# A change to a kernel

A Trainium2 kernel in raw Bass. Each change is traced through the code before it is run; then its result is given, and at the end why.

## The inputs

From the reference program:

~~~python
kernel_name = 'mk_audio_tower_d1_tok_audfeat768_r4_405c2b'
~~~

The reference program's inputs, by name, type and shape:

~~~text
x: float32 [4, 1024, 192]
L0_tok_w_dw: float32 [192, 1, 7]
L0_tok_b_dw: float32 [192]
L0_tok_w_pw: float32 [192, 192, 1]
L0_tok_b_pw: float32 [192]
L0_tok_gamma: float32 [192]
L0_tok_beta: float32 [192]
L0_attn_Wq: float32 [192, 192]
L0_attn_Wk: float32 [192, 192]
L0_attn_Wv: float32 [192, 192]
L0_attn_Wo: float32 [192, 192]
L0_ffn_Wg: float32 [192, 8]
L0_ffn_bg: float32 [8]
L0_ffn_W1: float32 [8, 192, 768]
L0_ffn_b1: float32 [8, 768]
L0_ffn_W2: float32 [8, 768, 192]
L0_ffn_b2: float32 [8, 192]
L0_ffn_Wv: float32 [192]
L0_ffn_bv: float32 []
L0_ffn_Wm: float32 [192]
L0_ffn_bm: float32 []
L0_ffn_Wo: float32 [2, 192]
L0_ffn_bo: float32 [192]
L0_ffn_bk_scale: float32 []
~~~

## The kernel

This version passes the check below. Parts that the changes do not touch are left out, as marked.

~~~python
from contextlib import ExitStack
import concourse.bass as bass
from concourse import mybir
P = 128
F32 = mybir.dt.float32
I32 = mybir.dt.int32
BF16 = mybir.dt.bfloat16
ALU = mybir.AluOpType
ACT = mybir.ActivationFunctionType
AX = mybir.AxisListType.X
B, S, D = 4, 1024, 192
DC = D // 2
DL = D - 128
TAPS = 7
HALO = TAPS // 2
N = S // 2
NT = N // P
TT = B * NT
NC = D // 2 + 1
NS = D // 2 - 1
NF = NT // 2
QT = N // 4
HEADS, HD = 12, 16
QUAD = 32
# ... lines 25 to 44 stand in the diff
SLOT_TILES = TT + E - 1
EARLY = TT - NT
SURE = -(-(EARLY * P - E * (P - 1)) // P)
PASSES = (slice(0, EARLY), slice(EARLY, TT))
# ... lines 49 to 51 left out
GR = 4
SL = LCH // GR
LEVELS = CH.bit_length() - 1
# ... lines 55 to 64 left out
        self.eng, self.sem, self.count = eng, sem, 0
# ... lines 66 to 77 left out
def build(nc, t):
    with ExitStack() as ctx:
        def sb(name, shape, dt=F32):
            return ctx.enter_context(nc.sbuf_tensor(name, shape, dt))
# ... lines 82 to 95 stand in the diff
        wpw = sb("wpw", [P, 2, D])
# ... lines 97 to 106 stand in the diff
        sel = sb("sel", [P, NT, P])
        pref = sb("pref", [P, HG * HC4])
# ... lines 109 to 113 left out
        wgm = sb("wgm", [DC + 1, 2, E + 1])
        w1a = sb("w1a", [P, E * HID])
# ... lines 116 to 119 left out
        at = 2 * NF * N
        xin = w2[:, at:at + 2 * (S + 2 * HALO)].rearrange("p (c n) -> p c n", c=2)
        at += 2 * (S + 2 * HALO)
        even, odd = (w2[:, at + 2 * P * i:at + 2 * P * i + 2 * P].rearrange("p (h n) -> p h n", h=2) for i in range(2))
        at += 4 * P
        even_s, odd_s = (w2[:, at + P * i:at + P * i + P] for i in range(2))
        at += 2 * P
        assert at <= E * HC * D
        def of_parity(ap, h):
            return ap.rearrange("p (n four) -> p n four", four=4)[:, :, 2 * h:2 * h + 2]
        def in_pairs(ap):
# ... lines 131 to 147 stand in the diff
        gh = sb("gh", [P, NF, D + NC])
        y = sb("y", [P, NT, D])
# ... lines 150 to 170 stand in the diff
        h_all = sb("h_all", [P, TT, D])
        x2_all = sb("x2_all", [P, TT, ROW])
# ... lines 173 to 196 left out
        at = 2 * 2 * P
# ... lines 198 to 230 left out
        lane_q = x2T[0:B * CH, 0, 2 * P:2 * P + 4]
        mask_q = x2T[0:B * CH, 1, 0:P].rearrange("p (q l) -> p q l", q=4)
        by_q = x2T[0:B * CH, 1, P:3 * P].rearrange("p (k q l) -> p k q l", k=2, q=4)
        f_rows = xp[:].rearrange("p k l g c -> p (k l g c)")[:, 0:P]
        sums_of = [ring[0][:, 0, :], ring[0][:, 1, :], ring[1][:, 0, :], ring[1][:, 1, :],
                   att[0], att[1], att[2], misc]
        scan_tab = xn[:].rearrange("p t d -> p (t d)")[:, 0:LEVELS * P + LEVELS * 16 + B * CH + P]
        shift = [scan_tab[:, P * i:P * i + P] for i in range(LEVELS)]
        unit = [scan_tab[:, LEVELS * P + 16 * i:LEVELS * P + 16 * i + 16] for i in range(LEVELS)]
        flip = scan_tab[:, LEVELS * (P + 16):LEVELS * (P + 16) + B * CH]
# ... lines 241 to 247 stand in the diff
        own_lane = [ap[:].rearrange("p e t -> p (e t)") for ap in (incl, excl)]
        own_value = [key[:].rearrange("p t e -> p (t e)")[:, LCH * i:LCH * i + LCH] for i in range(2)]
        assert 2 * B * CH == E * TT
        v_lanes = ffn_dram[0:B * N, D:D + 1].rearrange("(c l) one -> c (l one)", l=LCH)
        sc_dram = dram("scores_linear", (B * N,))
# ... lines 253 to 259 left out
        conv_done = sem("conv_done")
# ... lines 261 to 264 left out
        gh_zeroed, gh_copied = sem("gh_zeroed"), sem("gh_copied")
        row_done = sem("token_dft_done")
# ... lines 267 to 280 stand in the diff
        s_done = sem("scores_done")
        sq_done = sem("squared")
        p_ready = sem("weights_ready")
        av_done = sem("weights_used")
        ot_copied = sem("attention_sums_copied")
        tok_done = sem("attention_by_token")
        o_ready = sem("attention_normalised")
        back_done, back_copied = sem("attention_turned_back"), sem("attention_turned_back_copied")
        wo_done = sem("attention_projected")
# ... lines 290 to 303 left out
        s_w1a, s_w1b, s_w2 = sem("w1a_loaded"), sem("w1b_loaded"), sem("w2_loaded")
# ... lines 305 to 321 left out
        feat_ready, rows_done, rows_copied = sem("features_ready"), sem("features_in_rows"), sem("feature_rows_copied")
        ft_done, out_ready = sem("feature_terms_done"), sem("output_ready")
# ... lines 324 to 330 stand in the diff
               (b1t, "b1t")]
        TILE_PAIRS = (SLOT_TILES - 1) // 2
        LAST_PAIR = TILE_PAIRS - 1
        assert SLOT_TILES % 2 == 1
        IN_DRAM = SLOT_TILES - 2
        assert SURE == 5 and SURE % 2 == 1
# ... lines 337 to 350 left out
        def store_out(eng, odd):
            for i in range(2):
                for b in range(odd, B, 2):
                    eng.wait_ge(out_ready, B * i + b + 1)
                    first = NT * b + 2 * i
                    eng.dma_start(t["out"][P * first:P * first + 2 * P, :].rearrange("(n p) d -> p n d", p=P),
                                  h_all[:, first:first + 2, :]).then_inc(s_out, 16)
        @block.sync
        def _(sp):
            def load(dst, name, s):
                sp.dma_start(dst if isinstance(dst, bass.AP) else dst[:], t[name]).then_inc(s, 16)
            def load_x(b):
                if b > 0:
                    sp.wait_ge(tap_sums_done, min(b, 2))
                    sp.wait_ge(conv_done, 2 * b)
                sp.dma_start(xin[:, 0, HALO:HALO + S], t["x"][b, 0:P, :]).then_inc(s_x, 16)
                for h in range(2):
                    first = HALO - 2 * h
                    sp.dma_start(xin[rows_of(h), 1, first:first + S], t["x"][b, P:D, :]).then_inc(s_x, 16)
            load_x(0)
            for dst, name in FRONT:
                load(dst, name, s_wf)
            for dst, name in ATTN:
                load(dst, name, s_wa)
            load_x(1)
            def front(b):
# ... lines 377 to 423 stand in the diff
            load(scan_tab, "scan_tab", s_scan)
            def load_slots(i, slot):
                sp.dma_start(xs[slot][:, 0:D], xs_dram[bass.ds(i * P, P), 0:D]).then_inc(s_xs[slot], 16)
                sp.dma_start(xs[slot][:, D:2 * P], xs_dram[bass.ds(i * P, P), P:D]).then_inc(s_xs[slot], 16)
            def load_meta(part, first, last):
                sp.dma_start(meta[:, first:last, :], xs_dram[P * first:P * last, D:ROW].rearrange(
                    "(t p) k -> p t k", p=P)).then_inc(s_meta[part], 16)
# ... lines 431 to 443 left out
            sp.wait_ge(conv_done, 2 * B)
            sp.wait_ge(pw_done, 2 * B)
            sp.dma_start(wide[:], sc_dram[None, :].to_broadcast([P, B * N])).then_inc(s_sc_in, 16)
# ... lines 447 to 455 left out
            sp.dma_start(x2T[0:B * CH, 0, 0:2 * P + 4], t["row_tab"]).then_inc(s_rows, 16)
# ... lines 457 to 471 left out
        def _(pool):
            minus_one = pool.to_reg(-1.0)
            nc.gpsimd.memset(idle[:], 0.0).then_inc(idle_zeroed, 1)
            nc.gpsimd.memset(xin[:, :, 0:HALO - 2], 0.0).then_inc(pool_step, 1)
            nc.gpsimd.memset(xin[:, 0, HALO - 2:HALO], 0.0).then_inc(pool_step, 1)
            nc.gpsimd.memset(xin[:, :, HALO + S:], 0.0).then_inc(zeroed, 1)
            nc.gpsimd.memset(va[:], 0.0).then_inc(pool_step, 1)
            pool.wait_ge(pool_step, 3)
            nc.gpsimd.memset(va[:, :, :, HD:HD + 1], 1.0).then_inc(zeroed, 1)
            def front(b):
                pass
            def project(b):
                pass
# ... lines 485 to 492 stand in the diff
            for n, tiles in enumerate(PASSES):
                pool.wait_ge(x2_ready, (B - 1, B)[n])
# ... lines 495 to 509 left out
        def _(act):
            def front(b):
# ... lines 512 to 516 left out
                nc.scalar.activation(gh[0:1, 0, D:D + NC], ring[1][0:1, 1, 0:NC], ACT.Copy).then_inc(gh_copied, 1)
                act.wait_ge(col_done, 2 * b + 2)
                nc.scalar.activation(gh[:, :, 0:D], ring[0][:, :, 0:D], ACT.Copy).then_inc(gh_copied, 1)
                act.wait_ge(row_done, b + 1)
                if b > 0:
                    act.wait_ge(xn_ready, b)
                    act.wait_ge(xt_done, 2 * b)
                nc.scalar.activation(y[:, 0:2, 0:NC], ring4[1][:, 0:2, NS:D], ACT.Copy).then_inc(a_copied, 1)
                nc.scalar.activation(xn[:, 0:2, 0:NS], ring4[1][:, 0:2, 0:NS], ACT.Copy).then_inc(a_copied, 1)
            def attend(b):
                if b == B - 1:
                    for done in range(B - 1):
                        turned(done)
# ... lines 530 to 581 stand in the diff
                act.wait_ge(pre_done, b + 1)
                nc.scalar.activation(pref[0:NT, :], misc[0:NT, 2 * P:2 * P + HG * HC4], ACT.Copy
                                     ).then_inc(pre_copied, 1)
            for dst, name in CONV:
                act.dma_start(dst[:], t[name]).then_inc(s_wc, 16)
# ... lines 587 to 589 left out
            def copy_taps(n):
                act.wait_ge(tap_sums_done, n + 1)
                nc.scalar.activation(conv_s, att[n], ACT.Identity, bias=vec2[:, 0, 1:2]).then_inc(tap_sums_copied, 1)
            copy_taps(0)
            def exponents(n):
                act.wait_ge(nd_ready, n + 1)
# ... lines 596 to 609 stand in the diff
                act.wait_ge(xst_done, i + 1)
                ahead(act, up_done, i - 1)
                nc.scalar.activation(xsT[slot][:], att[slot][:, 0:2 * P].rearrange("p (c n) -> p c n", c=2),
                                     ACT.Copy).then_inc(xst_copied, 1)
            def gelu(i, slot):
# ... lines 615 to 617 left out
                for c in range(HC):
                    nc.scalar.activation(hT[slot][:, c, :], ring[slot][:, c % 2, P * (c // 2):P * (c // 2) + P],
                                         ACT.Gelu_apprx_tanh, bias=b1_col[slot][:, c:c + 1]
                                         ).then_inc(gelu_done, 1)
            def pair(i, last=False):
# ... lines 623 to 633 left out
            with act.Fori(1, TILE_PAIRS - 1) as i:
                pair(i)
            pair(LAST_PAIR, last=True)
            store_out(act, 1)
        @block.vector
        def _(dve):
            st = Steps(dve, dve_step)
            def convolve(b, halves=(0, 1)):
                dve.wait_ge(s_x, 48 * (b + 1))
                if b == 0:
# ... lines 644 to 657 stand in the diff
                        else:
                            st.settle(but=len(chains) - 1)
                            ins = nc.vector.scalar_tensor_tensor(dst, src, w, dst, ALU.mult, ALU.add)
                        st.mark(ins)
                st.settle()
                nc.vector.tensor_scalar(nz[:, 0:1], nz[:, 0:1], 1.0, None, ALU.mult).then_inc(conv_done, len(halves))
            def layernorm(src, dst):
                for i in range(NT):
                    st.mark(nc.vector.bn_stats(stats[:, i, :], src(i)))
# ... lines 667 to 681 left out
            def pool(b):
# ... lines 683 to 687 left out
                def fold(of, low, high, h):
                    near, far = of[:, 0:P], of[:, even_n - h:even_n - h - P:-1]
                    V.tensor_tensor(low, near, far, ALU.add).then_inc(pool_done, 1)
                    V.tensor_tensor(high[:, 1 - h:], near[:, 1 - h:], far[:, 1 - h:], ALU.subtract).then_inc(pool_done, 1)
# ... lines 692 to 701 left out
            def untangle(b):
                dve.wait_ge(row_done, b + 1)
                if b > 0:
                    dve.wait_ge(xt_done, 2 * b)
                st.mark(nc.vector.tensor_copy(y[:, 2:4, 0:NC], ring4[1][:, 2:4, NS:D]))
                nc.vector.tensor_copy(xn[:, 2:4, 0:NS], ring4[1][:, 2:4, 0:NS]).then_inc(y_done, 1)
# ... lines 708 to 713 left out
            def normalise(b):
                layernorm(lambda i: y[:, i, :], lambda i: y[:, i, :])
                if b == 0:
                    dve.wait_ge(s_wa, 16 * len(ATTN))
                else:
                    dve.wait_ge(xt_done, 2 * b)
# ... lines 720 to 725 left out
                nc.vector.tensor_copy(nz[:, 0:1], xn[:, 0, 0:1]).then_inc(xn_ready, 1)
            def front(b):
                pool(b)
                if b == 0:
                    convolve(1, (0,))
# ... lines 731 to 734 left out
                normalise(b)
# ... lines 736 to 757 stand in the diff
            def attend(b):
# ... lines 759 to 764 left out
            def divide(b):
                for a in range(2):
                    dve.wait_ge(tok_done, 2 * b + a + 1)
                    st.then(nc.vector.reciprocal(rden[:, a, :], by_token[:, a, :, HD]))
                    nc.vector.tensor_tensor(attended[:, a, :, :], by_token[:, a, :, 0:HD],
                                            rden[:, a, :, None].to_broadcast([P, 2 * HEADS, HD]), ALU.mult
                                            ).then_inc(o_ready, 1)
            def add_attended(b):
                dve.wait_ge(wo_done, b + 1)
# ... lines 774 to 780 left out
            def choose(n):
# ... lines 782 to 791 left out
                V.tensor_tensor(ex[:, tiles, :], le, over(mx), ALU.subtract).then_inc(nd_ready, 1)
# ... lines 793 to 796 left out
            def place(n):
# ... lines 798 to 809 left out
                first = tile_of(excl)[:, :, 0]
# ... lines 811 to 883 left out
            for m in (xnT, x2T):
                nc.vector.memset(m[DC:DC + 1, :, :], 1.0).then_inc(ones_rows, 1)
# ... lines 886 to 894 left out
            def fetch_w1(i, slot):
                e = dve.value_load(te_i[0:1, bass.ds(i, 1)], min_val=0, max_val=E - 1)
                ahead(dve, up_done, i - 1)
                V.tensor_copy(w1_wide[slot], w1a[:, bass.ds(e * HID, HID)]).then_inc(w1_fetched, 1)
                V.tensor_copy(w1_pair[slot], w1b[:, bass.ds(e * (HID // 2), HID // 2)]).then_inc(w1_fetched, 1)
# ... lines 900 to 925 left out
            def spread(i):
                part = i - IN_DRAM
                at_lane, at_step = meta[:, i, 2:3], meta[:, i, 3:4]
                if part == 0:
                    dve.wait_ge(s_ids, 16)
                one = own_lane[part]
                st.mark(V.tensor_scalar(own_value[part], lane_ids[:, 0:LCH], at_step, None, ALU.is_equal))
                st.then(V.tensor_scalar(one, lane_ids[:, ::-1], at_lane, None, ALU.is_equal))
# ... lines 934 to 941 stand in the diff
            fetch_w1(1, 1)
# ... lines 943 to 950 left out
            for i in range(SLOT_TILES - 1):
# ... lines 952 to 959 left out
                if i == 0:
                    dve.wait_ge(st_done, 1)
                    V.tensor_copy(score_t[:], misc[0:TT, 2 * P:3 * P]).then_inc(st_copied, 1)
# ... lines 963 to 974 left out
            V.tensor_copy(mask_t[:], misc[0:TT, 384:384 + P]).then_inc(mt_copied, 1)
# ... lines 976 to 981 left out
            by_group = v2[:].rearrange("p (g l) -> p g l", g=GR)
# ... lines 983 to 992 left out
            for k in range(2):
                src = qq[:, SL + 1 - k, :, :, :]
# ... lines 995 to 1076 left out
            V.tensor_scalar(f_rows, misc[:, 0:P], onecol[:, 0:1], None, ALU.add).then_inc(rows_copied, 1)
# ... lines 1078 to 1084 left out
        def _(pe):
            def keep_clock(n, bank=att[2]):
                for _ in range(n):
                    nc.tensor.matmul(bank[:, 0:2 * P], idle[:, 0:P], idle[:], start=True, stop=True)
            def pointwise(b):
                if b > 0:
                    pe.wait_ge(gh_copied, 2 * b)
# ... lines 1092 to 1104 stand in the diff
                    last = nc.tensor.matmul(ring[0][:, h, :], wpw[rows_of(h), 1, 0:P], conv_s[rows_of(h), :],
# ... lines 1106 to 1112 stand in the diff
                last.then_inc(pw_done, 1)
            def transform(b):
                middle = ring[1][:, 1, 0:NC]
                parts = ((even, even_s, slice(0, NC)), (odd, odd_s, slice(NC, D)))
                pe.wait_ge(pool_done, 8 * b + 4)
                for i in range(NF):
                    for src, _, dst in parts:
                        nc.tensor.matmul(ring[0][:, i, dst], src[:, i, :], dft_c[:, 0, dst], start=(dst.start == 0), stop=False)
# ... lines 1121 to 1140 left out
                last.then_inc(row_done, 1)
            def project(b):
# ... lines 1143 to 1173 stand in the diff
                pe.wait_ge(v_copied, b + 1)
                for j in range(NT):
                    last = nc.tensor.matmul(misc[0:NT, 2 * P:2 * P + HG * HC4], steps[:, j, :],
                                            va[:, j, :, 0:HR], start=(j == 0), stop=(j == NT - 1))
# ... lines 1178 to 1180 left out
            def turn_attended(b):
                pe.wait_ge(pre_copied, b + 1)
                pe.wait_ge(ot_copied, HG * (b + 1))
                for i in range(NT):
                    at = HG * HC4 * (i % 2)
                    nc.tensor.matmul(att[i // 2][:, at:at + HG * HC4], sel[:, i, :], pref[:], start=True, stop=False)
                    for g in range(HG):
                        last = nc.tensor.matmul(att[i // 2][:, at + HC4 * g:at + HC4 * g + HC4],
                                                oT[:, g, P * i:P * i + P], pick[:], start=False,
# ... lines 1190 to 1246 stand in the diff
                    pe.wait_ge(t2_copied, b - 1)
                for c in range(2):
                    for i in range(NT):
                        last = nc.tensor.transpose(turn_bank(b)[0:DC, c, P * i:P * i + P],
                                                   x2_all[:, NT * b + i, DC * c:DC * c + DC], ident[:])
                last.then_inc(t2_done, 1)
            def count(n):
# ... lines 1254 to 1257 left out
                nc.tensor.matmul(misc[:, 3 * P:3 * P + w], ones[:], chosen, start=True, stop=True).then_inc(cnt_done, 1)
            def logits(b):
                for i in range(NT):
                    at = 16 * (NT * b + i)
# ... lines 1262 to 1287 left out
            pe.wait_ge(s_wa, 16 * len(ATTN))
# ... lines 1289 to 1294 left out
            for b in range(1, B):
# ... lines 1296 to 1299 left out
                if b + 1 == B:
# ... lines 1301 to 1304 left out
                    for done in range(b):
                        if done == b - 1:
                            turn(done)
                        pe.wait_ge(t2_copied, done + 1)
# ... lines 1309 to 1312 left out
            pe.wait_ge(sq_done, NU * B)
# ... lines 1314 to 1321 left out
            def turn_slots(i, slot, loads):
# ... lines 1323 to 1325 left out
                nc.tensor.transpose(att[slot][:, P:2 * P], xs[slot][:, P:2 * P], ident[:]).then_inc(xst_done, 1)
            def up(i, slot):
# ... lines 1328 to 1334 left out
                for c in range(HC):
                    rows = slice((D - P) * (c % 2), (D - P) * (c % 2 + 1))
# ... lines 1337 to 1373 left out
            nc.tensor.transpose(misc[0:TT, 2 * P:3 * P], score[:], ident[:]).then_inc(st_done, 1)
# ... lines 1375 to 1386 left out
            nc.tensor.transpose(misc[0:TT, 384:384 + P], mask[:], ident[:]).then_inc(mt_done, 1)
# ... lines 1388 to 1395 left out
            for i in range(LEVELS):
                at = (att[0], misc)[i % 2][:, 16 * i:16 * i + 16]
# ... lines 1398 to 1417 left out
            for i in range(2):
                for b in range(B):
                    rows = slice(QUAD * b, QUAD * b + QUAD)
# ... lines 1421 to 1423 left out
def layouts(inp, np):
    a = {k: np.asarray(v) for k, v in inp.items()}
    def chunked(w):
        return np.ascontiguousarray(w.reshape(2, DC, -1).transpose(1, 0, 2))
    o = {}
    def long_short(w):
        return np.ascontiguousarray(np.stack([w[:P], np.concatenate([w[P:], w[P:]])], 1))
    o["x"] = np.ascontiguousarray(a["x"].transpose(0, 2, 1))
    o["w_dw"] = long_short(a["L0_tok_w_dw"][:, 0, :])
    o["vec2"] = np.ascontiguousarray(np.stack([long_short(a["L0_tok_b_dw"]), long_short(a["L0_tok_b_pw"])], 1))
# ... lines 1434 to 1445 stand in the diff
    by_tile = lambda table: np.ascontiguousarray(table[:N // 2].astype(f).reshape(P, NF, N))
    sine = np.sin(ang)
    sine[0] = 1 - 2 * (n % 2)
    o["cos_n"], o["sin_n"] = by_tile(np.cos(ang)), by_tile(sine)
    d = np.arange(D)
    ang = 2 * np.pi * ((d[:, None] * d[None, :]) % D) / D
    o["dft_c"] = long_short(np.concatenate([np.cos(ang[:, :NC]), np.sin(ang[:, 1:NC - 1])], 1).astype(f))
    p = np.arange(P)
    o["ident"] = np.eye(P, dtype=f)
# ... lines 1455 to 1468 left out
    row = P * np.arange(TT)[None, :] + p[:, None]
# ... lines 1470 to 1498 left out
    row = QUAD * (m // CH) + 2 * (m % CH // 4)
# ... lines 1500 to 1516 left out
~~~

## The check

Each version is built for the chip and then run in the instruction-level simulator with its race detector on. The run must end, and the outputs must be finite and agree with the reference within bounds. A version can fail by a data race, a semaphore race, a deadlock, NaN or inf, wrong values, a read of memory that it has not written, or a refusal by the build. The simulator fills memory that was never written with NaN and refuses most reads of bytes that still belong to an earlier tile.

## Change 1, to the kernel above

~~~diff
--- before.py
+++ after.py
@@ -25,20 +25,17 @@
 HG = HEADS // 4
 HR = HD + 1
 HC4 = 4 * HR
-PARTS = 3
-Q_PART = ((0,), (1,), (2,), (0, 1))
-K_PART = ((0, 1), (0, 1), (0, 1), (2,))
-FOUR = len(Q_PART)
-STACK_LOADS = 2 * FOUR
-PAIRS = HEADS // 2
-def pair_units(j, g):
-    return [(j, tuple(range(4 * g + 2 * i, 4 * g + 2 * i + 2))) for i in range(2)]
-GROUPS = [pair_units(0, g) for g in range(HG)]
-for g in range(HG):
-    GROUPS += [[(j, tuple(range(4 * g, 4 * g + 4)))] for j in (3, 2)] + [pair_units(1, g)]
-UNITS = [unit for group in GROUPS for unit in group]
+PAIR = 2
+BLOCKS = (((0, 0),), ((1, 0),), ((2, 0), (3, N // 2)))
+UNITS = [(g, blocks, pair) for g in range(HG) for blocks in BLOCKS for pair in range(2)]
 NU = len(UNITS)
-LAST_OF_HEADS = [max(n for n, (j, heads) in enumerate(UNITS) if heads[0] // 4 == g) for g in range(HG)]
+PER_GROUP = NU // HG
+def unit_width(u):
+    j, at = UNITS[u][1][-1]
+    return at + N - P * j
+def unit_heads(u):
+    g, _, pair = UNITS[u]
+    return [4 * g + 2 * pair + i for i in range(PAIR)]
 E, HID = 8, 768
 HC = HID // P
 UPS = HC // 2
@@ -82,14 +79,21 @@
         def sem(name):
             return ctx.enter_context(nc.semaphore(name))
         ring = [ctx.enter_context(nc.psum_tensor(f"ring{i}", [P, 2, 512], F32)) for i in range(2)]
-        att_all = ctx.enter_context(nc.psum_tensor("att", [P, HG, 512], F32))
-        att = [att_all[:, i, :] for i in range(HG)]
-        misc = ctx.enter_context(nc.psum_tensor("misc", [P, 512], F32))
+        upper = ctx.enter_context(nc.psum_tensor("upper", [P, 4, 512], F32))
+        att_all = upper[:, 0:HG, :]
+        att = [upper[:, i, :] for i in range(HG)]
+        misc = upper[:, 3, :]
+        score_banks = [ring[0][:, :, :], ring[1][:, :, :], upper[:, 2:4, :]]
+        def score_bank(b, u):
+            return score_banks[u % (3 if b < B - 1 else 2)]
         def squares(u):
-            j, heads = UNITS[u]
-            return (prob if len(heads) == 2 else prob4)[:, u % 4, :, 0:N - P * j]
+            return prob[:, u % 4, :, 0:unit_width(u)]
         def turn_bank(b):
             return ring[b % 2]
+        def back_ring(b):
+            return ring[0 if b == B - 1 else 1]
+        def back_bank(b):
+            return back_ring(b)[:, :, :].rearrange("p c n -> p (c n)")[:, 0:N + N // 2]
         ring4 = [r[:, :, :].rearrange("p a (b n) -> p (a b) n", b=2) for r in ring]
         wdw = sb("wdw", [P, 2, TAPS])
         vec2 = sb("vec2", [P, 2, 2])
@@ -97,10 +101,9 @@
         dft_c = sb("dft_c", [P, 2, D])
         gamma = sb("gamma", [P, D])
         beta = sb("beta", [P, D])
-        wq = sb("wq", [DC, 2, D])
-        wk = sb("wk", [DC, 2, D])
-        wv = sb("wv", [DC, 2, D])
-        wo = sb("wo", [DC, 2, D])
+        wqk = sb("wqk", [P, 2, 2 * HG, P])
+        wv = sb("wv", [P, 2, D])
+        wo = sb("wo", [P, 2, D])
         ident = sb("ident", [P, P])
         tri_strict = sb("tri_strict", [P, P])
         pick = sb("pick", [P, HC4])
@@ -131,17 +134,14 @@
             return ap.rearrange("p (n two) -> p n two", two=2)
         def rows_of(h):
             return slice(DL * h, DL * h + DL)
-        w1b_area = sb("w1b", [P, E * HID])
-        w1b = w1b_area[:, 0:E * HID // 2]
-        stacks = w1b_area[:].bitcast(BF16).rearrange("p (s h n) -> p s h n", s=2, h=HEADS)
-        q_stack, k_stack = stacks[:, 0, :, :], stacks[:, 1, :, :]
+        w1b = sb("w1b", [P, E * HID // 2])
         idle = sb("idle", [P, 2 * P], BF16)
         wvrow = sb("wvrow", [P, D])
         bvcol = sb("bvcol", [P, 1])
         scale3 = sb("scale3", [P, 1])
         onecol = sb("onecol", [P, 1])
         wide = sb("wide", [P, 2 * S])
-        conv = wide[:, 0:S].rearrange("p (h n) -> p h n", h=2)
+        conv = wide[:, 0:S]
         conv_s = wide[:, S:S + N]
         pooled = sb("pooled", [P, 2, N // 2 + 1])
         pooled_s = sb("pooled_s", [P, N // 2 + 1])
@@ -150,21 +150,20 @@
         xn = sb("xn", [P, NT, D])
         xnT = sb("xnT", [DC + 1, 2, N])
         x2T = sb("x2T", [DC + 1, 2, N])
-        q_area = sb("q_area", [P, 2 * HID])
-        k_area = sb("k_area", [P, 2 * HID])
-        assert PARTS * N <= 2 * HID
-        q_parts, k_parts = ([area[0:DC, i * N:i * N + N].bitcast(BF16).rearrange("p (c n) -> p c n", c=2)
-                             for i in range(PARTS)] for area in (q_area, k_area))
-        rest = x2T[0:DC, :, :]
+        xT = sb("xT", [P, N + N // 2])
+        xT_long, xT_short = xT[:, 0:N], xT[:, N:]
+        qk = sb("qk", [P, 2 * HG, N])
+        qk_flat = qk[:].rearrange("p g n -> p (g n)")
+        q_area, k_area = (qk_flat[:, 2 * HID * i:2 * HID * i + 2 * HID] for i in range(2))
         va = sb("va", [P, NT, HEADS, QUAD])
         probs = sb("probs", [P, 4 * 2 * N])
         taps = probs[:, 0:TAPS * P].rearrange("p (k c) -> p k c", k=TAPS)
         prob = probs[:].rearrange("p (a h n) -> p a h n", a=4, h=2)
-        prob4 = probs[:].rearrange("p (a h n) -> p a h n", a=4, h=4)
         by_token = att_all[:, 0:2, 0:2 * HG * HC4].rearrange("p a (h d) -> p a h d", d=HR)
         attended = probs[:, 0:NT * D].rearrange("p (a h d) -> p a h d", a=2, d=HD)
         att_tok = probs[:, 0:NT * D].rearrange("p (t d) -> p t d", d=D)
-        att_T = probs[0:DC, S:S + 2 * N].rearrange("p (c n) -> p c n", c=2)
+        att_T = probs[:, S:S + N + N // 2]
+        att_T_long, att_T_short = att_T[:, 0:N], att_T[:, N:]
         projected = att_all[:, 0:2, 0:2 * D].rearrange("p a (i d) -> p a i d", i=2)
         oT = sb("oT", [P, HG, N])
         rden = sb("rden", [P, 2, 2 * HEADS])
@@ -241,7 +240,6 @@
         both_ways = scan_tab[0:B * CH, LEVELS * (P + 16) + B * CH:]
         def dram(name, shape, dt=F32):
             return nc.dram_tensor(name, shape, dt, kind="Internal").ap()
-        part_dram = [dram(f"{n}_parts", (PARTS, HD, HEADS, N), BF16) for n in "qk"]
         xs_dram = dram("tokens_by_expert", (SLOT_TILES * P, ROW))
         ffn_dram = dram("ffn_by_token", (B * N + SLOT_TILES * P, D + 1))
         lane_ids = cnt[:].rearrange("p e t -> p (e t)")
@@ -267,14 +265,9 @@
         a_copied = sem("cosine_part_copied")
         y_done = sem("y_done")
         xn_ready = sem("xn_ready")
-        q1_ready, q2_ready, q3_ready = sem("q_part1"), sem("q_part2"), sem("q_part3")
-        k1_ready, k2_ready, k3_ready = sem("k_part1"), sem("k_part2"), sem("k_part3")
-        q_rest, k_rest = sem("q_rest"), sem("k_rest")
-        s_part_out = [sem("q_parts_stored"), sem("k_parts_stored")]
-        s_stack = sem("stacks_loaded")
         xt_done = sem("xn_transposed")
         xt_copied = sem("xnT_copied")
-        q_done, k_done, v_done = sem("q_done"), sem("k_done"), sem("v_done")
+        qk_done, qk_copied, v_done = sem("qk_done"), sem("qk_copied"), sem("v_done")
         v_copied = sem("v_copied")
         pre_done = sem("prefix_done")
         pre_copied = sem("prefix_copied")
@@ -324,7 +317,7 @@
         block = ctx.enter_context(nc.Block())
         CONV = [(wdw, "w_dw"), (vec2, "vec2"), (ident, "ident")]
         FRONT = [(wpw, "w_pw"), (dft_c, "dft_c"), (cos_n, "cos_n"), (sin_n, "sin_n")]
-        ATTN = [(gamma, "gamma"), (beta, "beta"), (wq, "wq"), (wk, "wk"), (wv, "wv"),
+        ATTN = [(gamma, "gamma"), (beta, "beta"), (wqk, "wqk"), (wv, "wv"),
                 (wo, "wo"), (pick, "pick"), (sel, "sel"), (pref, "pref"), (steps, "steps"), (ones, "ones")]
         MOE = [(tri_strict, "tri_strict"), (rev, "rev"), (thr, "thr"), (tidx, "tidx"), (wgm, "wgm"),
                (wvrow, "wvrow"), (bvcol, "bvcol"), (onecol, "onecol"), (scale3, "scale3"), (token_row, "token_row"),
@@ -377,47 +370,21 @@
                 if 0 < b < B - 1:
                     load_x(b + 1)
             def project(b):
-                def store_parts(dram_, parts, ready, out):
-                    for i in range(PARTS):
-                        sp.wait_ge(ready[i], b + 1)
-                        if b > 0 and i == 0:
-                            sp.wait_ge(s_stack, 16 * STACK_LOADS * b)
-                        for o in range(2):
-                            sp.dma_start(dram_[i, :, 6 * o:6 * o + 6, :].rearrange("d h n -> d (h n)"),
-                                         parts[i][:, o, :]).then_inc(out, 16)
-                store_parts(part_dram[0], q_parts, (q1_ready, q2_ready, q3_ready), s_part_out[0])
-                store_parts(part_dram[1], k_parts, (k1_ready, k2_ready, k3_ready), s_part_out[1])
-                sp.wait_ge(s_part_out[0], 16 * 2 * PARTS * (b + 1))
-                if b > 0:
-                    sp.wait_ge(s_done, NU * b)
-                def load_rows(dst, dram_, parts):
-                    if len(parts) == 1:
-                        src = dram_[parts[0]].rearrange("d h n -> d (h n)")[:, None, :].to_broadcast(
-                            [HD, 2, HEADS * N])
-                    else:
-                        src = dram_[0:2].rearrange("i d h n -> d i (h n)")
-                    sp.dma_start(dst.rearrange("p h n -> p (h n)"), src).then_inc(s_stack, 16)
-                for j, parts in enumerate(Q_PART):
-                    load_rows(q_stack[j::FOUR, :, :], part_dram[0], parts)
-                sp.wait_ge(s_part_out[1], 16 * 2 * PARTS * (b + 1))
-                for j, parts in enumerate(K_PART):
-                    load_rows(k_stack[j::FOUR, :, :], part_dram[1], parts)
+                pass
             def attend(b):
                 pass
             sp.dma_start(xs_dram, t["empty_rows"]).then_inc(s_fill, 16)
             for dst, name in MOE:
                 load(dst, name, s_wm)
             sp.dma_start(w1a[:], t["w1a"]).then_inc(s_w1a, 16)
+            sp.dma_start(w1b[:], t["w1b"]).then_inc(s_w1b, 16)
             sp.wait_ge(idle_zeroed, 1)
             sp.dma_start(v_lanes, idle[0:B * CH, 0:2 * LCH].bitcast(F32),
                          allow_slow_non_contiguous=True).then_inc(s_vzero, 16)
             order(front, project, attend)
             sp.wait_ge(row_done, B)
             sp.wait_ge(conv_done, 2 * B)
-            sp.wait_ge(s_stack, 16 * STACK_LOADS * B)
             sp.dma_start(w2[:], t["w2"]).then_inc(s_w2, 16)
-            sp.wait_ge(s_done, NU * B)
-            sp.dma_start(w1b, t["w1b"]).then_inc(s_w1b, 16)
             sp.wait_ge(wo_done, B)
             sp.dma_start(b2, t["b2"].to_broadcast([P, E * D])).then_inc(s_w2, 16)
             sp.wait_ge(xt_done, 2 * B)
@@ -485,8 +452,12 @@
             def attend(b):
                 for n in range(NU):
                     pool.wait_ge(sq_done, NU * b + n + 1)
-                    diag = squares(n)[:, :, 0:P]
-                    nc.gpsimd.affine_select(diag, diag, [[0, len(UNITS[n][1])], [1, P]], ALU.is_ge, minus_one,
+                    if len(UNITS[n][1]) == 1:
+                        diag, heads = squares(n)[:, :, 0:P], [[0, PAIR]]
+                    else:
+                        diag = squares(n).rearrange("p h (k n) -> p h k n", n=P)[:, :, ::2, :]
+                        heads = [[0, PAIR], [0, 2]]
+                    nc.gpsimd.affine_select(diag, diag, heads + [[1, P]], ALU.is_ge, minus_one,
                                             base=0, channel_multiplier=-1).then_inc(p_ready, 1)
             order(front, project, attend)
             pool.wait_ge(s_fill, 16)
@@ -530,52 +501,48 @@
                 if b == 0:
                     act.wait_ge(s_wa, 16 * len(ATTN))
                 for n in range(NU):
-                    j, heads = UNITS[n]
                     act.wait_ge(s_done, NU * b + n + 1)
                     if n == 0 and b > 0:
                         act.wait_ge(wo_done, b)
                     if n >= 4 or b > 0:
                         act.wait_ge(av_done, NU * b + n - 3)
-                    bank = (ring if len(heads) == 2 else ring4)[n % 2]
-                    nc.scalar.activation(squares(n), bank[:, :, 0:N - P * j], ACT.Square,
+                    nc.scalar.activation(squares(n), score_bank(b, n)[:, :, 0:unit_width(n)], ACT.Square,
                                          bias=ones[:, 0:1], scale=0.25).then_inc(sq_done, 1)
                     if b == B - 1 and n == 3:
                         exponents(0)
-            def sums(b):
-                for g in range(HG):
-                    act.wait_ge(av_done, NU * b + LAST_OF_HEADS[g] + 1)
-                    if g == 0 and b > 0:
-                        act.wait_ge(tok_done, 2 * b)
-                    nc.scalar.activation(oT[:, g, :], att[g], ACT.Copy).then_inc(ot_copied, 1)
+                    if n > PER_GROUP and n % PER_GROUP == 3:
+                        sums(b, n // PER_GROUP - 1)
+                sums(b, HG - 1)
+            def sums(b, g):
+                act.wait_ge(av_done, NU * b + PER_GROUP * (g + 1))
+                if g == 0 and b > 0:
+                    act.wait_ge(tok_done, 2 * b)
+                nc.scalar.activation(oT[:, g, :], att[g % 2], ACT.Copy).then_inc(ot_copied, 1)
             def turned_back(b):
-                act.wait_ge(back_done, b + 1)
-                nc.scalar.activation(att_T, ring[0][0:DC, :, :], ACT.Copy).then_inc(back_copied, 1)
+                act.wait_ge(back_done, 2 * b + 2)
+                nc.scalar.activation(att_T, back_bank(b), ACT.Copy).then_inc(back_copied, 1)
             def project(b):
                 if b == 0:
                     copy_taps(1)
                 if b > 0:
                     act.wait_ge(v_done, b)
-                for c in range(2):
+                for c, part in enumerate((xT_long, xT_short)):
                     act.wait_ge(xt_done, 2 * b + c + 1)
-                    nc.scalar.activation(xnT[0:DC, c, :], ring[0][0:DC, c, :], ACT.Copy).then_inc(xt_copied, 1)
-                if b > 0:
-                    sums(b - 1)
-                for s, part, ready1, ready2, rest_ready, r, out in (
-                        (q_done, q_parts, q1_ready, q2_ready, q_rest, 1, s_part_out[0]),
-                        (k_done, k_parts, k1_ready, k2_ready, k_rest, 0, s_part_out[1])):
-                    act.wait_ge(s, b + 1)
+                    nc.scalar.activation(part, ring[0][:, c, 0:N >> c], ACT.Copy).then_inc(xt_copied, 1)
+                for r in range(HG):
+                    act.wait_ge(qk_done, HG * b + r + 1)
                     if b > 0:
-                        act.wait_ge(out, 16 * 2 * PARTS * b)
-                    nc.scalar.activation(part[0][:], ring[r][0:DC, :, :], ACT.Copy).then_inc(ready1, 1)
-                    act.wait_ge(rest_ready, b + 1)
-                    nc.scalar.activation(part[1][:], rest, ACT.Copy).then_inc(ready2, 1)
+                        act.wait_ge(s_done, NU * b)
+                    nc.scalar.activation(qk[:, 2 * r:2 * r + 2, :].rearrange("p i (h n) -> p i h n", h=2),
+                                         ring[(r + 1) % 2][:, :, :].rearrange("p h (i n) -> p i h n", i=2),
+                                         ACT.Copy).then_inc(qk_copied, 1)
                 act.wait_ge(v_done, b + 1)
                 if b == 0:
                     act.wait_ge(zeroed, 2)
                 else:
                     act.wait_ge(av_done, NU * b)
                 nc.scalar.activation(va[:, :, :, 0:HD],
-                                     ring4[1][:, :, 0:D].rearrange("p t (h d) -> p t h d", d=HD),
+                                     ring4[0][:, :, 0:D].rearrange("p t (h d) -> p t h d", d=HD),
                                      ACT.Copy).then_inc(v_copied, 1)
                 if b > 0:
                     turned_back(b - 1)
@@ -596,14 +563,11 @@
                 nc.scalar.activation(ex[:, PASSES[n], :], ex[:, PASSES[n], :], ACT.Exp).then_inc(ex_ready, 1)
             def turned(b):
                 act.wait_ge(t2_done, b + 1)
-                if b == 0:
-                    act.wait_ge(k3_ready, B)
                 if b >= 2:
                     act.wait_ge(lg_done, b - 1)
                 nc.scalar.activation((xnT, x2T)[b % 2][0:DC, :, :], turn_bank(b)[0:DC, :, :],
                                      ACT.Copy).then_inc(t2_copied, 1)
             order(front, project, attend)
-            sums(B - 1)
             turned_back(B - 1)
             turned(B - 1)
             def copy_slots(i, slot):
@@ -644,14 +608,13 @@
                     dve.wait_ge(s_wc, 16 * len(CONV))
                 if b > 0:
                     dve.wait_ge(pw_done, 2 * b)
-                long = lambda h: (xin[:, 0, :], conv[:, h, :], h, 0)
-                chains = [long(h) for h in halves]
-                if b >= 2 and 0 in halves:
-                    chains.append((xin[:, 1, :], conv_s, 0, 1))
+                first, last = S // 2 * halves[0], S // 2 * (halves[-1] + 1)
+                chains = [(0, conv[:, first:last])]
+                if b >= 2:
+                    chains.append((1, in_pairs(conv_s)))
                 for tap in range(TAPS):
-                    for src, dst, h, c in chains:
-                        dst = in_pairs(dst)
-                        src = of_parity(src[:, tap:tap + S], h)
+                    for c, dst in chains:
+                        src = xin[:, 0, tap + first:tap + last] if c == 0 else of_parity(xin[:, 1, tap:tap + S], 0)
                         w = wdw[:, c, tap:tap + 1]
                         if tap == 0:
                             ins = nc.vector.tensor_scalar(dst, src, w, vec2[:, 0, c:c + 1], ALU.mult, ALU.add)
@@ -736,22 +699,10 @@
                 if b == 0:
                     convolve(1, (1,))
                 elif b < B - 1:
-                    convolve(b + 1, (0,))
+                    convolve(b + 1)
             def project(b):
-                for src, part, ready1, rest_ready, ready2, ready3 in (
-                        (ring[1], q_parts, q1_ready, q_rest, q2_ready, q3_ready),
-                        (ring[0], k_parts, k1_ready, k_rest, k2_ready, k3_ready)):
-                    dve.wait_ge(ready1, b + 1)
-                    nc.vector.tensor_tensor(rest, src[0:DC, :, :], part[0][:], ALU.subtract
-                                            ).then_inc(rest_ready, 1)
-                    dve.wait_ge(ready2, b + 1)
-                    dve.wait_ge(rest_ready, b + 1)
-                    nc.vector.tensor_tensor(part[2][:], rest, part[1][:], ALU.subtract).then_inc(ready3, 1)
-                    dve.wait_ge(ready3, b + 1)
                 if b > 0:
                     divide(b - 1)
-                    if b < B - 1:
-                        convolve(b + 1, (1,))
                 if b == B - 1:
                     add_attended(b - 1)
                     normalise_again(b - 1)
@@ -934,8 +885,7 @@
                 st.then(V.scalar_tensor_tensor(one, lane_ids, at_lane, one, ALU.is_equal, ALU.add))
             dve.wait_ge(te_ready, 1)
             dve.wait_ge(s_w1a, 16)
-            dve.wait_ge(s_part_out[0], 16 * 2 * PARTS * B)
-            dve.wait_ge(s_part_out[1], 16 * 2 * PARTS * B)
+            dve.wait_ge(s_done, NU * B)
             divide(B - 1)
             dve.wait_ge(s_w1b, 16)
             fetch_w1(0, 0)
@@ -1092,13 +1042,11 @@
                     ahead(pe, back_copied, b - 1)
                     pe.wait_ge(y_done, b)
                     pe.wait_ge(a_copied, 2 * b)
-                if b == 1:
-                    pe.wait_ge(k_rest, 1)
-                    pe.wait_ge(v_copied, 1)
-                pe.wait_ge(conv_done, 2 * b + 1)
+                    pe.wait_ge(qk_copied, HG * b)
+                    pe.wait_ge(v_copied, b)
+                pe.wait_ge(conv_done, 2 * b + 2)
                 for h in range(2):
-                    pe.wait_ge(conv_done, 2 * b + 1 + h)
-                    nc.tensor.matmul(ring[0][:, h, :], wpw[:, 0, 0:P], conv[:, h, :], start=True, stop=False)
+                    nc.tensor.matmul(ring[0][:, h, :], wpw[:, 0, 0:P], of_parity(conv, h), start=True, stop=False)
                 if b < 2:
                     pe.wait_ge(tap_sums_copied, b + 1)
                 for h in range(2):
@@ -1106,7 +1054,7 @@
                                             start=False, stop=True)
                 last.then_inc(pw_done, 1)
                 for h in range(2):
-                    nc.tensor.matmul(ring[1][rows_of(h), 0, :], wpw[:, 0, P:D], conv[:, h, :], start=True, stop=False)
+                    nc.tensor.matmul(ring[1][rows_of(h), 0, :], wpw[:, 0, P:D], of_parity(conv, h), start=True, stop=False)
                 for h in range(2):
                     last = nc.tensor.matmul(ring[1][rows_of(h), 0, :], wpw[rows_of(h), 1, P:D], conv_s[rows_of(h), :],
                                             start=False, stop=True)
@@ -1143,31 +1091,35 @@
                 pe.wait_ge(xn_ready, b + 1)
                 if b > 0:
                     pe.wait_ge(sq_done, NU * b)
-                for c in range(2):
-                    for i in range(NT):
-                        last = nc.tensor.transpose(ring[0][0:DC, c, P * i:P * i + P],
-                                                   xn[:, i, DC * c:DC * c + DC], ident[:])
-                    last.then_inc(xt_done, 1)
+                turned_chunks(ring[0], xn, xt_done)
                 if b == 0:
                     keep_clock(10, misc)
-                for r, w, s in ((1, wq, q_done), (0, wk, k_done)):
-                    for c in range(2):
-                        if r == 1:
-                            pe.wait_ge(xt_copied, 2 * b + c + 1)
-                        for o in range(2):
-                            last = nc.tensor.matmul(ring[r][0:DC, o, :], w[:, c, DC * o:DC * o + DC],
-                                                    xnT[0:DC, c, :], start=(c == 0), stop=(c == 1))
-                    last.then_inc(s, 1)
+                for r in range(HG):
+                    out = ring[(r + 1) % 2]
+                    if r == 0:
+                        pe.wait_ge(xt_copied, 2 * b + 1)
+                    elif r == 1:
+                        pe.wait_ge(xt_copied, 2 * b + 2)
+                    else:
+                        pe.wait_ge(qk_copied, HG * b + 1)
+                    for h in range(2):
+                        for i in range(2):
+                            nc.tensor.matmul(out[:, h, 2 * P * i:2 * P * i + 2 * P], wqk[:, 0, 2 * r + i, :],
+                                             xT_long[:, 2 * P * h:2 * P * h + 2 * P], start=(i == 0), stop=False)
+                    if r == 0:
+                        pe.wait_ge(xt_copied, 2 * b + 2)
+                    for i in range(2):
+                        for h in range(2):
+                            last = nc.tensor.matmul(out[:, h, 2 * P * i:2 * P * i + 2 * P],
+                                                    wqk[rows_of(h), 1, 2 * r + i, :], xT_short[rows_of(h), :],
+                                                    start=False, stop=(i == 1))
+                    last.then_inc(qk_done, 1)
+                    if r == 1 and b > 0:
+                        turn_attended(b - 1)
+                pe.wait_ge(qk_copied, HG * b + 2)
+                by_tile([ring4[0][:, i, 0:D] for i in range(NT)], xT, wv, v_done)
                 if b > 0:
-                    turn_attended(b - 1)
-                pe.wait_ge(q_rest, b + 1)
-                for i in range(NT):
-                    for c in range(2):
-                        last = nc.tensor.matmul(ring4[1][:, i, 0:D], xnT[0:DC, c, P * i:P * i + P],
-                                                wv[:, c, :], start=(c == 0), stop=(c == 1))
-                last.then_inc(v_done, 1)
-                if b > 0:
-                    pe.wait_ge(k_rest, b + 1)
+                    pe.wait_ge(qk_copied, HG * b + 3)
                     turn_back(b - 1)
                 else:
                     keep_clock(8, misc)
@@ -1190,57 +1142,71 @@
                                                 stop=(g == HG - 1))
                     if i % 2:
                         last.then_inc(tok_done, 1)
+            def turned_chunks(out, rows, done):
+                for i in range(NT):
+                    last = nc.tensor.transpose(out[:, 0, P * i:P * i + P], rows[:, i, 0:P], ident[:])
+                last.then_inc(done, 1)
+                for i in (0, 2, 1, 3):
+                    last = nc.tensor.matmul(out[rows_of(i // 2), 1, P * (i % 2):P * (i % 2) + P], rows[:, i, P:D],
+                                            ident[:], start=True, stop=True)
+                last.then_inc(done, 1)
+            def by_tile(out, chunks, w, done):
+                for i in range(NT):
+                    nc.tensor.matmul(out[i], chunks[:, P * i:P * i + P], w[:, 0, :], start=(i % 2 == 0), stop=False)
+                for i in (0, 2, 1, 3):
+                    rows, at = rows_of(i // 2), N + P * (i % 2)
+                    last = nc.tensor.matmul(out[i], chunks[rows, at:at + P], w[rows, 1, :],
+                                            start=False, stop=(i % 2 == 1))
+                last.then_inc(done, 1)
             def turn_back(b):
-                for i in range(NT):
-                    if i % 2 == 0:
-                        pe.wait_ge(o_ready, 2 * b + i // 2 + 1)
-                    for c in range(2):
-                        last = nc.tensor.transpose(ring[0][0:DC, c, P * i:P * i + P],
-                                                   att_tok[:, i, DC * c:DC * c + DC], ident[:])
-                last.then_inc(back_done, 1)
+                pe.wait_ge(o_ready, 2 * b + 2)
+                turned_chunks(back_ring(b), att_tok, back_done)
             def output(b):
                 pe.wait_ge(back_copied, b + 1)
-                for i in range(NT):
-                    for c in range(2):
-                        last = nc.tensor.matmul(projected[:, i // 2, i % 2, :], att_T[:, c, P * i:P * i + P],
-                                                wo[:, c, :], start=(c == 0), stop=(c == 1))
-                last.then_inc(wo_done, 1)
+                by_tile([projected[:, i // 2, i % 2, :] for i in range(NT)], att_T, wo, wo_done)
             def attend(b):
-                pe.wait_ge(s_stack, 16 * STACK_LOADS * (b + 1))
+                pe.wait_ge(qk_copied, HG * (b + 1))
+                sets = 3 if b < B - 1 else 2
                 def scores(n):
-                    j, heads = UNITS[n]
-                    bank = (ring if len(heads) == 2 else ring4)[n % 2]
+                    g, blocks, _ = UNITS[n]
+                    bank = score_bank(b, n)
                     if n == 1 and b < B - 1:
                         pe.wait_ge(y_done, b + 2)
                         pe.wait_ge(a_copied, 2 * (b + 2))
-                    if n >= 2:
-                        pe.wait_ge(sq_done, NU * b + n - 1)
-                    for at, h in enumerate(heads):
-                        last = nc.tensor.matmul(bank[:, at, 0:N - P * j],
-                                                k_stack[:, h, P * j:P * j + P], q_stack[:, h, P * j:N],
-                                                start=True, stop=True)
+                    if n == 2 and sets == 3:
+                        pe.wait_ge(pre_copied, b + 1)
+                    if n >= sets:
+                        pe.wait_ge(sq_done, NU * b + n - sets + 1)
+                    for j, at in blocks:
+                        for i, head in enumerate(unit_heads(n)):
+                            rows = slice(QUAD * (head % 4), QUAD * (head % 4) + HD)
+                            last = nc.tensor.matmul(bank[:, i, at:at + N - P * j],
+                                                    qk[rows, HG + g, P * j:P * j + P], qk[rows, g, P * j:N],
+                                                    start=True, stop=True)
                     last.then_inc(s_done, 1)
                 def values(n):
-                    j, heads = UNITS[n]
+                    g, blocks, _ = UNITS[n]
                     if n == 0 and b > 0:
                         pe.wait_ge(attn_added, b)
-                    pe.wait_ge(p_ready, NU * b + n + 1)
-                    for at, h in enumerate(heads):
-                        g, q = divmod(h, 4)
-                        last = nc.tensor.matmul(att[g][QUAD * q:QUAD * q + QUAD, P * j:N],
-                                                va[:, j, h, :], squares(n)[:, at, :],
-                                                start=(j == 0), stop=(j == 1))
-                    last.then_inc(av_done, 1)
-                first = [sum(len(group) for group in GROUPS[:i]) for i in range(len(GROUPS) + 1)]
-                for n in range(NU + 2):
+                    if n == 2 * PER_GROUP:
+                        pe.wait_ge(ot_copied, HG * b + 1)
+                    pe.wait_ge(p_ready, NU * b + n + 2)
+                    for j, at in blocks:
+                        for u in (n, n + 1):
+                            for i, h in enumerate(unit_heads(u)):
+                                q = h % 4
+                                last = nc.tensor.matmul(att[g % 2][QUAD * q:QUAD * q + QUAD, P * j:N],
+                                                        va[:, j, h, :], squares(u)[:, i, at:at + N - P * j],
+                                                        start=(j == 0), stop=(j == 3))
+                    last.then_inc(av_done, 2)
+                for n in range(0, NU + 2, 2):
                     if n < NU:
                         scores(n)
+                        scores(n + 1)
                     if b == B - 1 and n == 4:
                         count(0)
-                    for i in range(len(GROUPS)):
-                        if first[i + 1] - 1 == n - 2:
-                            for u in range(first[i], first[i + 1]):
-                                values(u)
+                    if n > 0:
+                        values(n - 2)
             def turn(b):
                 pe.wait_ge(x2_ready, b + 1)
                 if b >= 2:
@@ -1434,12 +1400,13 @@
     o["w_pw"] = long_short(a["L0_tok_w_pw"][:, :, 0].T)
     o["gamma"] = np.ascontiguousarray(np.broadcast_to(a["L0_tok_gamma"], (P, D)))
     o["beta"] = np.ascontiguousarray(np.broadcast_to(a["L0_tok_beta"], (P, D)))
-    def by_dim(w):
-        return w.T.reshape(D, 2, PAIRS, HD).transpose(0, 1, 3, 2).reshape(D, D)
-    o["wq"] = chunked(by_dim(a["L0_attn_Wq"]))
-    o["wk"] = chunked(by_dim(a["L0_attn_Wk"]))
-    o["wv"] = chunked(a["L0_attn_Wv"].T)
-    o["wo"] = chunked(a["L0_attn_Wo"].T)
+    def by_group(w):
+        groups = np.zeros((D, HG, 4, QUAD), w.dtype)
+        groups[:, :, :, :HD] = w.T.reshape(D, HG, 4, HD)
+        return groups.reshape(D, HG, P)
+    o["wqk"] = long_short(np.concatenate([by_group(a["L0_attn_Wq"]), by_group(a["L0_attn_Wk"])], 1))
+    o["wv"] = long_short(a["L0_attn_Wv"].T)
+    o["wo"] = long_short(a["L0_attn_Wo"].T)
     f = np.float32
     n = np.arange(N)
     ang = 2 * np.pi * ((n[:, None] * n[None, :]) % N) / N
~~~

### Trace

1. Hunks in order.
- Constants: `UNITS` has 3×3×2 = 18 units, `NU` = 18, `PER_GROUP` = 6; `unit_width` is 512, 384, 384 (256+512−384).
- PSUM: `upper` holds att[0..2] and `misc`; the third score set is `upper[:, 2:4]`, that is att[2] and `misc`. `back_ring` is ring[1], ring[0] for b = 3.
- SBUF: `wqk` [128,2,6,128], `wv`/`wo` long/short, `w1b` halved, `conv` flat, new `xT` [128,768] and `qk` [128,6,512]; `q_area`/`k_area` alias `qk`; `att_T` is probs[1024:1792].
- `part_dram` and the part semaphores go; `qk_done`, `qk_copied` come.
- SP: `project` emptied, `w1b` loaded early.
- Pool: 4-dimensional `affine_select`.
- ACT: `sums` moves into `attend`; new xT, qk and va copies.
- DVE: token-order `convolve`, both halves in `front`; `project` loses the splits.
- PE: new `pointwise` waits, `project`, `turned_chunks`, `by_tile`, `scores`, `values`.
- `layouts`: heads padded to 32 columns.

2. Call order. `order` is left out. The wait `pe.wait_ge(y_done, b + 2)` in attend(b) puts front(b+1) before attend(b); `pe.wait_ge(sq_done, NU * b)` puts project(b) after attend(b−1).

3. Does `convolve` compute the same thing? dst is conv[:, first:last], src is xin[:, 0, tap+first:tap+last]; for halves (1,), tap 6: columns 518 to 1030, the end of the 1030-column row. `of_parity(conv, h)` gives [128,256,2], 512 moving elements, the tokens the old `in_pairs`/`of_parity` pair held. `conv_done` rises by `len(halves)`: convolve(1,(0,)) and convolve(1,(1,)) bring 2 to 4, convolve(2) to 6, convolve(3) to 8 = 2B. `pointwise(b)` waits 2b+2, met at each b.

4. Can `pointwise` deadlock or overwrite rings? It waits `qk_copied` ≥ 3b and `v_copied` ≥ b, both from project(b−1), which precedes front(b+0)'s successor in the order of step 2. Put exactly: pointwise(b) sits after project(b−1), as the removed `k_rest`/`v_copied` waits at b = 1 show for that trip. Scores of attend(b−2) and `back_bank(b−2)`: the latter is covered by `ahead(pe, back_copied, b - 1)`; ACT issues `v_copied` of project(b−1) after all squares of attend(b−2), and PE project(b−1) already waited `sq_done` ≥ 18(b−1). Closed by those waits.

5. `turned_chunks(ring[0], ...)`. Bank 0 takes four transposes, 512 columns. Bank 1 takes [64,128] blocks: i = 0,1 on partitions 0–63, i = 2,3 on 64–127, columns 0–255. K is 128 throughout, so these are column tiles, which the Trainium skill (PSUM — Partial Sum Buffer) lets share a bank. ACT copies `ring[0][:, c, 0:N >> c]`: 512, then 256 columns, every one written. The copy of bank 0 runs beside PE writes to bank 1 only.

6. QK rounds, b = 1. r = 0 writes ring[1] after `xt_copied` 3; r = 1 writes ring[0] after `xt_copied` 4, which also frees both ring[0] banks; r = 2 rewrites ring[1] after `qk_copied` 4. In bank h, `start=(i == 0)` clears the bank and writes columns 0–255; i = 1 finds clear bits and overwrites 256–511; the short matmuls add on both. Row tile h writes only bank h in the short phase. The ACT copy maps bank h, block i to qk[2r+i, 256h:], so slots 0–2 are Q and 3–5 are K, matching `qk[rows, HG + g]`. It waits `s_done` ≥ 18b before overwriting `qk`.

7. `by_tile` for V into ring4[0], after `qk_copied` 3b+2 (round 1 read out). Tiles 0,1 share bank 0, tiles 2,3 bank 1; start falls on i = 0 and 2 only. Short order 0,2,1,3: rows 0–63 go to bank 0, rows 64–127 to bank 1. ACT reads `ring4[0]` after `v_done`. For `output`, `projected[:, i // 2, i % 2]` has the same bank split, with `att_T[rows, 512+128(i%2)]` matching the `back_bank` flattening 0:768. `turn_back(b−1)` writes ring[1] after `qk_copied` 3b+3; `back_done` rises twice per b and ACT waits 2b+2.

8. Scores. Heads i = 0,1 sit on row tiles 0,32 or 64,96, K = 16, and write banks i of the set. For the two-block units the order is (j2,i0),(j2,i1),(j3,i0),(j3,i1): one row tile per bank. Consecutive units use different sets; reuse waits `sq_done` ≥ 18b+n−sets+1. Unit n = 4 writes 0:256 and 256:384, each with start; data of the first block survives the second start, and ACT reads 0:384. The scores are fp32 matmuls in place of the three-part bf16 sum.

9. Third set against `misc` and att[2]. n = 2 waits `pre_copied` ≥ b+1 before overwriting the prefix in `misc`. The next prefix matmul follows `sq_done` ≥ 18b in project. `keep_clock(8, misc)` precedes it on PE. For b = 3 sets = 2, so `count(0)` has `misc` alone. Apart from `keep_clock(10, misc)`, also in PE `project`, the other `keep_clock` and `logits` calls are in left-out lines.

10. Values, b = 0. Loop n = 0,2,…,18: scores(n), scores(n+1), values(n−2). values(0) waits `p_ready` 2, j = 0, start per quadrant q; values(2) adds j = 1; values(4) adds j = 2, 3. `av_done` rises by 2 at 2,4,…,18. ACT waits `av_done` ≥ n−3: n = 4 waits 1, met by the jump to 2 from values(0), which frees slots 0 and 1. Can different increments meet an odd value? One engine makes all increments and matmuls complete in order, so the same instruction meets it each time. values(0) is issued after scores(3) and needs squares 0,1 only, so no cycle forms.

11. att[g % 2]. `sums(b,0)` fires at n = 9, waiting `av_done` 18b+6 from values(4), issued after scores(7), which needs `sq_done` 5. values(12) rewrites att[0] after `ot_copied` 3b+1. `sums(b,1)` at n = 15 waits 12; `sums(b,2)` waits 18. n = 3 is excluded by `n > PER_GROUP`. `turn_attended` waits `ot_copied` 3(b+1). values(6) first writes att[1]; values(0) already waited `attn_added`. The oT write waits `tok_done` 2b.

12. Pool mask. For two-block units width 384 = 3×128, `::2` picks blocks 0 and 2, the diagonals of j = 2 (at 0) and j = 3 (at 256). The pattern has three free dims, with `[[0,2],[0,2],[1,128]]` matching. `att_T` in slot 1 is freed by `wo_done` at n = 0.

13. Removed waits. `k3_ready` guarded `rest` in x2T, now unused. `s_stack` guarded stacks. `fetch_w1` follows `s_done` ≥ 72, the last read of `qk`. The `w2` load loses only `s_stack`; `row_done` and `conv_done` remain. q_area and k_area total 3072 columns, equal to `qk`. SBUF shrinks overall: −12 KiB w1b, +3 KiB xT, about +3 KiB weights.

14. Weighing. No printed line gives a certain fault. The riskiest new access is the third score set over att[2] and `misc`, closed by `pe.wait_ge(pre_copied, b + 1)` and the `sq_done` waits. Next come the odd-valued `av_done` waits, which could be flagged as a semaphore race. The forecast is a pass, with a race in left-out lines the leading alternative.

Verdict before the run: it passes the check (chance of passing: 62 in 100).

### Result

The version passed the check. It also gave the right result on a Trainium2 chip.

## Why change 1 passed

A near version failed with a data race:

~~~text
PsumBankConflict: PSUM bank conflict (core 0): PE WRITE(ring1) and the earlier PE WRITE(ring1) both use PSUM bank 2, partitions 0-31, and nothing orders them: the earlier instruction is PE instruction #201 and engine PE is only synchronized with PE instructions through #188. PSUM collision: two Tensor Engine matmuls from different row tiles (stationary operands at SBUF partitions 0 and 64, tiling mode 64x128) write the same PSUM bank quadrant (partitions 0-127 and 0-127) without ordering. The PE array runs different row tiles of one tiling mode concurrently; on trn2 this is NRT error 1004 (PSUM_COLLISION) at 4 or more fp32 columns per matmul and silently wrong sums at 1-2 columns.
[cut]
~~~

From that version to this one:

~~~diff
--- before.py
+++ after.py
@@ -534,6 +534,7 @@
                     if b > 0:
                         act.wait_ge(s_done, NU * b)
-                    nc.scalar.activation(qk[:, 2 * r:2 * r + 2, :], ring[(r + 1) % 2][:, :, :], ACT.Copy
-                                         ).then_inc(qk_copied, 1)
+                    nc.scalar.activation(qk[:, 2 * r:2 * r + 2, :].rearrange("p i (h n) -> p i h n", h=2),
+                                         ring[(r + 1) % 2][:, :, :].rearrange("p h (i n) -> p i h n", i=2),
+                                         ACT.Copy).then_inc(qk_copied, 1)
                 act.wait_ge(v_done, b + 1)
                 if b == 0:
@@ -1102,14 +1103,15 @@
                     else:
                         pe.wait_ge(qk_copied, HG * b + 1)
-                    for i in range(2):
-                        nc.tensor.matmul(out[:, i, :], wqk[:, 0, 2 * r + i, :], xT_long, start=True, stop=False)
+                    for h in range(2):
+                        for i in range(2):
+                            nc.tensor.matmul(out[:, h, 2 * P * i:2 * P * i + 2 * P], wqk[:, 0, 2 * r + i, :],
+                                             xT_long[:, 2 * P * h:2 * P * h + 2 * P], start=(i == 0), stop=False)
                     if r == 0:
                         pe.wait_ge(xt_copied, 2 * b + 2)
-                    for n in range(2):
-                        for i in range(2):
-                            h = (i + n) % 2
-                            last = nc.tensor.matmul(out[:, i, 2 * P * h:2 * P * h + 2 * P],
+                    for i in range(2):
+                        for h in range(2):
+                            last = nc.tensor.matmul(out[:, h, 2 * P * i:2 * P * i + 2 * P],
                                                     wqk[rows_of(h), 1, 2 * r + i, :], xT_short[rows_of(h), :],
-                                                    start=False, stop=(n == 1))
+                                                    start=False, stop=(i == 1))
                     last.then_inc(qk_done, 1)
                     if r == 1 and b > 0:
~~~

The riskiest place is the short phase of the Q/K projection in PE `project`. Its stationary operands `wqk[rows_of(h), 1, 2 * r + i, :]` start at SBUF partition 0 or 64, so they are two row tiles. The rule, in the message and in the Trainium skill (PSUM — Partial Sum Buffer): two TensorE writes from different row tiles of one tiling mode into one bank × quadrant collide unless something orders them, and the PE queue alone does not.

The near version wrote `out[:, i, 2 * P * h:2 * P * h + 2 * P]` with `h = (i + n) % 2`. Bank i took h = 0 and h = 1 in turn, with no semaphore between. The message names `ring1`, PSUM bank 2, stationary operands at partitions 0 and 64, tiling mode 64x128; likely round r = 0, whose `out` is `ring[1]`.

This version writes `out[:, h, 2 * P * i:2 * P * i + 2 * P]`, so row tile h touches bank h only. Two groups now share a bank, so `start=(i == 0)` clears the bits once and i = 1 overwrites columns 256–511. The ACT copy swaps h and i back through its two `rearrange` calls. `by_tile` and `scores` keep the same one-tile-per-bank split. The result was also right on the chip.

The trace in hindsight. Step 6 decided it: "Row tile h writes only bank h in the short phase"; steps 7 and 8 checked `by_tile` and `scores` alike. Step 14 ranked the third score set as riskiest, while the near run broke on the row tiles of step 6. Step 2 inferred the call order from waits, since `order` is left out; steps 4, 9 and 13 rested on it or on left-out lines. The pass settles, for the check, the doubts over the odd `av_done` waits and over `keep_clock` and `logits` in left-out lines.

To carry over. When a change adds matmuls whose stationary operands start at different partitions (0 and 64), list the PSUM bank each row tile writes and check that no bank × quadrant takes two row tiles of one tiling mode without a wait that covers the earlier matmul or an explicit drain between. Where accumulation groups are then open at once in one bank × quadrant, check that only the first matmul there has `start`.
